# A change to a kernel

A Trainium2 kernel in raw Bass. Each change is traced through the code before it is run; then its result is given, and at the end why.

## The inputs

From the reference program:

~~~python
kernel_name = 'mk_lm_tower_d2_tok_ids256_r4_ddc9a3'
~~~

The reference program's inputs, by name, type and shape:

~~~text
x: int32 [32, 512]
L0_tok_token_W: float32 [128, 64]
L0_tok_pe: float32 [128, 64]
L0_attn_Wq: float32 [64, 64]
L0_attn_Wk: float32 [64, 64]
L0_ffn_route_id: int32 [64]
L0_ffn_Wi: float32 [128, 64]
L0_ffn_bi: float32 [128]
L0_ffn_Wr: float32 [2, 16, 128, 128]
L0_ffn_br: float32 [2, 16, 128]
L0_ffn_Ws: float32 [2, 1, 128, 128]
L0_ffn_bs: float32 [2, 1, 128]
L0_ffn_Wo: float32 [64, 128]
L0_ffn_bo: float32 [64]
L1_attn_Wq: float32 [64, 64]
L1_attn_bq: float32 [64]
L1_attn_Wk: float32 [64, 64]
L1_attn_bk: float32 [64]
L1_attn_Wv: float32 [64, 64]
L1_attn_bv: float32 [64]
L1_attn_Wo: float32 [64, 64]
L1_attn_bo: float32 [64]
L1_ffn_Wg: float32 [64, 8]
L1_ffn_bg: float32 [8]
L1_ffn_W1: float32 [8, 64, 128]
L1_ffn_b1: float32 [8, 128]
L1_ffn_W2: float32 [8, 128, 64]
L1_ffn_b2: float32 [8, 64]
~~~

## The kernel

This version passes the check below. Parts that the changes do not touch are left out, as marked.

~~~python
from contextlib import ExitStack
import numpy as np
import concourse.bass as bass
from concourse import mybir
F32 = mybir.dt.float32
F32R = mybir.dt.float32r
BF16 = mybir.dt.bfloat16
I32 = mybir.dt.int32
ALU = mybir.AluOpType
ACT = mybir.ActivationFunctionType
AX = mybir.AxisListType.X
P = 128
NSEQ, SEQ, D = 32, 512, 64
NT = SEQ // P
HID = 128
# ... lines 16 to 23 left out
SCALE = D ** -0.5
GROUP = SEQ * NSEQ // 64
NG = SEQ // GROUP
WROW = HID + 1
# ... lines 28 to 41 left out
class NormSignals:
    def __init__(self, sem, tag):
        self.xh_done = sem(f"{tag}_xh_done")
        self.sqsum_ready = sem(f"{tag}_sqsum_ready")
        self.sum_ready = sem(f"{tag}_sum_ready")
        self.xc_ready = sem(f"{tag}_xc_ready")
        self.sq_ready = sem(f"{tag}_sq_ready")
        self.var_ready = sem(f"{tag}_var_ready")
# ... lines 50 to 52 left out
        self.h_done = sem(f"{tag}_h_done")
class AttentionSignals(NormSignals):
    def __init__(self, sem, tag):
        super().__init__(sem, tag)
        self.k2_ready = sem(f"{tag}_k2_ready")
        self.v_ready = sem(f"{tag}_v_ready")
        self.q_ps = sem(f"{tag}_q_ps")
        self.qh_ready = sem(f"{tag}_qh_ready")
        self.ql_ready = sem(f"{tag}_ql_ready")
        self.s_ps = sem(f"{tag}_s_ps")
        self.max_ready = sem(f"{tag}_max_ready")
        self.m_ps = sem(f"{tag}_m_ps")
        self.m_ready = sem(f"{tag}_m_ready")
# ... lines 66 to 73 stand in the diff
        self.v_ps = sem(f"{tag}_v_ps")
        self.vh_done = sem(f"{tag}_vh_done")
class RoutedSignals(NormSignals):
    def __init__(self, sem, tag):
        super().__init__(sem, tag)
        self.wc_ready = sem(f"{tag}_wc_ready")
        self.wi_ps = sem(f"{tag}_wi_ps")
        self.h0_ready = sem(f"{tag}_h0_ready")
        self.l0_ps = sem(f"{tag}_l0_ps")
        self.h1_ready = sem(f"{tag}_h1_ready")
        self.l1_ps = sem(f"{tag}_l1_ps")
        self.h2_ready = sem(f"{tag}_h2_ready")
        self.o_ps = sem(f"{tag}_o_ps")
        self.ot_ready = sem(f"{tag}_ot_ready")
        self.back_ps = sem(f"{tag}_back_ps")
class MixtureSignals(NormSignals):
    def __init__(self, sem, tag):
# ... lines 91 to 104 left out
        self.o_ps = sem(f"{tag}_o_ps")
        self.ot_ready = sem(f"{tag}_ot_ready")
        self.back_ps = sem(f"{tag}_back_ps")
def sweep(eng, body, first=4, last=NSEQ - 4):
    for i in range(first):
        body(i, i % 2)
    with eng.Fori(first // 2, last // 2) as pair:
        body(pair * 2, 0)
        body(pair * 2 + 1, 1)
    for i in range(last, NSEQ):
        body(i, i % 2)
def known(i):
    return isinstance(i, int)
def has(i):
    return not known(i) or i < NSEQ
def tower_kernel(nc, tokens, route, pack, experts, out, pos_dram):
    at, width = columns()
    n_split = at[SPLIT[-1][0]][1]
    with ExitStack() as ctx:
        def sb(name, shape, dt=F32):
            return ctx.enter_context(nc.sbuf_tensor(name, shape, dt))
        def ps(name):
            return ctx.enter_context(nc.psum_tensor(name, [P, 512], F32))
        def sem(name):
            return ctx.enter_context(nc.semaphore(name))
# ... lines 130 to 133 left out
        WR = sb("WR", [P, 2, NG, NLAY0 * WROW])
        WS = sb("WS", [P, NLAY0 * WROW])
        WC = sb("WC", [P, 2, NG, NLAY0 * WROW])
        AH = sb("AH", [P, P], F32R)
        AL = sb("AL", [P, P], F32R)
        VHL = sb("VHL", [P, 2 * D], F32R)
        B2 = sb("B2", [P, 2 * D], F32R)
        GHL = sb("GHL", [P, 2 * NEXP1], F32R)
        T3 = sb("T3", [P, 2, 3, D], BF16)
        rest = sb("rest", [P, 2, D])
        VB = sb("VB", [P, D])
        IR = sb("IR", [P, P], F32R)
        half = sb("half", [P, NT])
        ninv = sb("ninv", [P, NT])
        route_sb = sb("route_sb", [1, NSEQ * NG], I32)
        tk = sb("tk", [P, NSEQ * NT], I32)
        sc = [sb(f"sc{k}", [P, NSEQ * NT]) for k in range(8)]
        posb = sb("posb", [NSEQ, 2, LOAD, SEQ])
        OH = sb("OH", [P, 2, SEQ], BF16)
# ... lines 153 to 159 stand in the diff
        X2 = sb("X2", [P, 2, SEQ], F32R)
        KS = sb("KS", [P, 2, SEQ], F32R)
        K2 = sb("K2", [P, 2, SEQ], F32R)
        QH = sb("QH", [P, 2, SEQ], F32R)
        Q2 = sb("Q2", [P, 2, SEQ], F32R)
        V1 = sb("V1", [P, 2, NT, D + 1])
        PT = sb("PT", [P, 2, NT, SEQ])
        nmax = sb("nmax", [P, 2, NT], F32R)
        rec = sb("rec", [P, NT])
        ON = sb("ON", [P, NT, D])
        OT = sb("OT", [P, 2, SEQ])
        F0 = sb("F0", [P, 2, SEQ])
        F1 = sb("F1", [P, 2, SEQ])
        F2 = sb("F2", [P, 2, SEQ])
        idb = PT[:, :, :, :].bitcast(I32)
        G = PT[:, :, :, :].rearrange("p a t n -> p (a t) n")
        GH = sb("GH", [P, NEXP1, SEQ], F32R)
        GL = sb("GL", [P, NEXP1, SEQ], F32R)
# ... lines 178 to 182 left out
        MK = sb("MK", [P, NT, P])
        bank = [ps(f"bank{k}") for k in range(8)]
# ... lines 185 to 187 left out
        def wh(name, rows=P):
            a, b = at[name]
            return WH[0:rows, a:b]
        def wl(name, rows=P):
            a, b = at[name]
            return WL[0:rows, a:b]
        def f32(ap):
            return ap.bitcast(F32)
        def hb(i):
            return H[:, bass.ds(i, 1), :, :].rearrange("p a t d -> p (a t) d")
        def over(ap, n):
            return ap.unsqueeze(2).to_broadcast([P, NT, n])
# ... lines 200 to 206 stand in the diff
        a0, a1 = AttentionSignals(sem, "a0"), AttentionSignals(sem, "a1")
        f0, f1 = RoutedSignals(sem, "f0"), MixtureSignals(sem, "f1")
        block = ctx.enter_context(nc.Block())
        @block.sync
        def _(sp):
            sp.dma_start(tk[:, :].rearrange("p (s t) -> p s t", t=NT),
                         tokens.rearrange("s (p t) -> p s t", t=NT)).then_inc(tok_in, 16)
            sp.dma_start(W[:, :], pack).then_inc(pack_in, 16)
            sp.dma_start(route_sb[:, :], route).then_inc(route_in, 16)
            sp.wait_ge(parts_ready, 1)
            sp.dma_start(pos_dram.rearrange("s (p t) -> p s t", t=NT),
                         sc[7][:, :].rearrange("p (s t) -> p s t", t=NT)).then_inc(pos_out, 16)
# ... lines 219 to 234 left out
                    sp.dma_start(WR[:, par, g, :],
                                 experts[bass.ds(expert, 1), :, :].rearrange("a p n -> p (a n)"))\
                        .then_inc(routed_in[par], 16)
            sp.wait_ge(route_in, 16)
            sweep(sp, load_experts)
            out_rows = out.rearrange("b (p t) d -> p b (t d)", t=NT)
            def store(i, par):
                sp.wait_ge(f1.h_done, i + 1)
                sp.dma_start(out_rows[:, bass.ds(i, 1), :],
                             H[:, bass.ds(i, 1), :, :].rearrange("p a t d -> p a (t d)")).then_inc(stored, 16)
            sweep(sp, store)
            sp.wait_ge(stored, 16 * NSEQ)
# ... lines 247 to 254 stand in the diff
            pl.memset(f32(K2[:, :, :]), 1.0).then_inc(consts_set, 1)
# ... lines 256 to 316 stand in the diff
            sc_ = nc.scalar
            def embed(i, par):
                act.wait_ge(emb_ready, i + 1)
                sc_.activation(hb(i), bank[par][:, 0:NT * D].rearrange("p (t d) -> p t d", t=NT),
                               ACT.Copy).then_inc(h0_ready, 1)
            sweep(act, embed)
            def evac_x(s, i, par):
                act.wait_ge(s.xt_ready, i + 1)
                if s is a0 and (not known(i) or i >= 2):
                    act.wait_ge(s.st_ps, i * NT - 4)
                sc_.activation(X2[:, par, :], bank[0][:, :], ACT.Copy).then_inc(s.x2_ready, 1)
            def evac_o(s, src, rows, i, par):
                if s is f1:
                    act.wait_ge(s.down_ps, i * NEXP1 + NEXP1)
                else:
                    act.wait_ge(s.o_ps, i + 1)
                if not known(i) or i >= 2:
                    act.wait_ge(s.back_ps, i - 1)
                if s is f0:
                    ins = sc_.activation(OT[0:rows, par, :], src[0:rows, :], ACT.Identity, bias=w("bo0", D))
                else:
                    ins = sc_.activation(OT[0:rows, par, :], src[0:rows, :], ACT.Copy)
                ins.then_inc(s.ot_ready, 1)
            def attention(s, layer):
                def evac_q(i, par):
                    act.wait_ge(s.q_ps, i + 1)
                    if layer == 0:
                        sc_.activation(QH[:, par, :], bank[1][:, :], ACT.Copy).then_inc(s.qh_ready, 1)
                    else:
                        sc_.activation(QH[:, par, :], bank[1][:, :], ACT.Identity,
                                       bias=w("bq")).then_inc(s.qh_ready, 1)
                        act.wait_ge(s.k_ps, i + 1)
                        sc_.activation(KS[:, par, :], bank[3][:, :], ACT.Identity,
                                       bias=w("bk")).then_inc(s.kh_ready, 1)
                evac_x(s, 0, 0)
# ... lines 352 to 359 stand in the diff
                        evac_q(i + 1, 1 - par)
                    for kt in range(NT):
                        act.wait_ge(s.st_ps, i * NT + (kt + 1))
                        if kt == 0 and (not known(i) or i >= 2):
                            act.wait_ge(s.o_ps, i - 1)
                        sc_.activation(PT[:, par, kt, :], bank[4 + kt % 2][:, :], ACT.Exp,
                                       scale=SCALE).then_inc(s.e_ready, 1)
# ... lines 367 to 373 stand in the diff
            def ffn0_in(i, par):
                act.wait_ge(f0.wi_ps, i + 1)
                sc_.activation(F0[:, par, :], bank[1][:, :], ACT.Relu, bias=w("bi")).then_inc(f0.h0_ready, 1)
            evac_x(f0, 0, 0)
            ffn0_in(0, 0)
            evac_x(f0, 1, 1)
            def ffn0(i, par):
                if has(i + 2):
                    evac_x(f0, i + 2, par)
                if has(i + 1):
                    ffn0_in(i + 1, 1 - par)
                act.wait_ge(f0.l0_ps, i + 1)
                act.wait_ge(f0.wc_ready, i + 1)
                for g in range(NG):
                    ins = sc_.activation(group(F1[:, par, :], g), group(bank[2][:, :], g), ACT.Relu,
                                         bias=WC[:, par, g, HID:HID + 1])
                ins.then_inc(f0.h1_ready, 1)
                if not known(i) or i >= 2:
                    evac_o(f0, bank[4], D, i - 2, par)
# ... lines 393 to 395 left out
            evac_o(f0, bank[4], D, NSEQ - 2, 0)
            evac_o(f0, bank[4], D, NSEQ - 1, 1)
            act.wait_ge(f0.h_done, NSEQ)
            attention(a1, 1)
            act.wait_ge(a1.h_done, NSEQ)
# ... lines 401 to 416 left out
            def ffn1(i, par):
# ... lines 418 to 420 left out
                if has(i + 1):
                    masks(i + 1, 1 - par)
                if not known(i) or i >= 1:
                    evac_o(f1, bank[6 - par], P, i - 1, 1 - par)
                gelu(i, 6)
                gelu(i, 7)
                if has(i + 2):
                    evac_x(f1, i + 2, par)
            sweep(act, ffn1)
            evac_o(f1, bank[6], P, NSEQ - 1, 1)
        @block.vector
        def _(dve):
            v = nc.vector
            count = [0]
            def link(ins):
                count[0] += 1
                ins.then_inc(dve_chain, 1)
                dve.wait_ge(dve_chain, count[0])
# ... lines 439 to 444 left out
            while dist < NSEQ:
                k = dist * NT
                link(v.tensor_tensor(t0[:, k:], all_pad[:, k:], sep[:, :-k], ALU.mult))
                link(v.tensor_tensor(t1[:, k:], all_pad[:, k:], all_pad[:, :-k], ALU.mult))
# ... lines 449 to 452 left out
            link(v.tensor_tensor(skip[:, NT:], pad[:, NT:], sep[:, :-NT], ALU.mult))
# ... lines 454 to 456 left out
            while dist < NSEQ:
                k = dist * NT
                link(v.tensor_tensor(t0[:, k:], run[:, k:], run[:, :-k], ALU.add))
# ... lines 460 to 463 left out
            link(v.scalar_tensor_tensor(pos, skip, -2.0 * NSEQ, pos, ALU.mult, ALU.add))
# ... lines 465 to 478 left out
            for l in range(NLAY0):
                link(v.tensor_tensor(WS[:, l * WROW:l * WROW + HID], WS[:, l * WROW:l * WROW + HID],
                                     w("ident"), ALU.add))
# ... lines 482 to 498 left out
                if i >= 2:
                    dve.wait_ge(emb_ready, i - 1)
                v.tensor_scalar(OH[:, par, :].rearrange("k (t p) -> k t p", t=NT),
                                idb[:, at_[0], at_[1], :].rearrange("k (p t) -> k t p", t=NT),
                                w("iota"), None, ALU.is_equal).then_inc(oh_ready, 1)
                v.tensor_scalar(OP[:, par, :].rearrange("k (t p) -> k t p", t=NT),
                                posb[:, at_[0], at_[1], :].rearrange("k (p t) -> k t p", t=NT),
                                w("iota", NSEQ), None, ALU.is_equal).then_inc(op_ready, 1)
            for i in range(NSEQ):
                one_hots(i, i % 2)
            def norm_sum(s, i, par):
# ... lines 510 to 521 stand in the diff
                dve.wait_ge(s.xs_ready, i + 1)
                dve.wait_ge(consts_set, CONSTS)
                v.tensor_copy(V1[:, par, :, 0:D], XN[:, par, :, :]).then_inc(s.v_ready, 1)
            def copy_k(s, keys, made, i, par):
                dve.wait_ge(made, i + 1)
                if not known(i) or i >= 2:
                    dve.wait_ge(s.st_ps, i * 4 - 4)
                dve.wait_ge(consts_set, CONSTS)
                v.tensor_copy(K2[0:D, par, :], f32(keys[0:D, par, :])).then_inc(s.k2_ready, 1)
            def attention(s, base, layer):
                keys, made = (X2, s.x2_ready) if layer == 0 else (KS, s.kh_ready)
                def low_parts(i, par):
# ... lines 534 to 538 left out
                    v.scalar_tensor_tensor(Q2[0:D, par, :], bank[1][0:D, :], w("bq", D), f32(QH[0:D, par, :]),
                                           ALU.add, ALU.subtract).then_inc(s.ql_ready, 1)
                    dve.wait_ge(s.kh_ready, i + 1)
                    a = at["bk"][0]
                    v.scalar_tensor_tensor(KS[D:P, par, :], bank[3][D:P, :], W[D:P, a:a + 1],
                                           f32(KS[D:P, par, :]), ALU.add, ALU.subtract).then_inc(s.kl_ready, 1)
                    dve.wait_ge(s.v_ps, i + 1)
                    o = bank[2][:, :].rearrange("p (t a d) -> p t a d", t=NT, a=2)
                    v.tensor_tensor(V1[:, par, :, 0:D], o[:, :, 0, :],
                                    VB[:, :].unsqueeze(1).to_broadcast([P, NT, D]), ALU.add).then_inc(s.vh_done, 1)
                    dve.wait_ge(s.vh_done, i + 1)
                    v.tensor_tensor(V1[:, par, :, 0:D], o[:, :, 1, :], V1[:, par, :, 0:D],
                                    ALU.add).then_inc(s.v_ready, 1)
                def maxima(i, par):
                    for t in range(NT):
                        dve.wait_ge(s.s_ps, i * NT + (t + 1))
# ... lines 555 to 562 stand in the diff
                    v.tensor_tensor(ON[:, :, :], o[:, :, 0:D], over(rec[:, :], D), ALU.mult).then_inc(dve_chain, 1)
# ... lines 564 to 582 stand in the diff
                            copy_v(s, i + 1, 1 - par)
                        copy_k(s, keys, made, i + 1, 1 - par)
                    if has(i + 3):
                        norm_squares(s, i + 3, 1 - par)
                    if not known(i) or i >= 1:
                        finish(i - 1, 1 - par)
                    if has(i + 1):
                        maxima(i + 1, 1 - par)
                sweep(dve, body)
                finish(NSEQ - 1, 1)
            dve.wait_ge(h0_ready, NSEQ)
            attention(a0, count[0], 0)
            dve.wait_ge(a0.h_done, NSEQ)
            base = count[0] + 2 * NSEQ
            def experts_of(i, par):
# ... lines 598 to 602 left out
                for g in range(NG):
                    ins = v.tensor_tensor(WC[:, par, g, :], WR[:, par, g, :], WS[:, :], ALU.add)
                ins.then_inc(f0.wc_ready, 1)
            def group(ap, g):
                return ap.rearrange("k (t g p) -> k g t p", t=NT, g=NG)[:, g, :, :]
            def layer1(i, par):
                dve.wait_ge(f0.l1_ps, i + 1)
                for g in range(NG):
                    ins = v.tensor_scalar(group(F2[:, par, :], g), group(bank[3][:, :], g),
                                          WC[:, par, g, WROW + HID:WROW + HID + 1], 0.0, ALU.add, ALU.max)
                ins.then_inc(f0.h2_ready, 1)
            def add_back(s, i):
                dve.wait_ge(s.back_ps, i + 1)
# ... lines 616 to 627 stand in the diff
                if not known(i) or i >= 1:
                    layer1(i - 1, 1 - par)
                if has(i + 1):
                    experts_of(i + 1, 1 - par)
            sweep(dve, ffn0)
            add_back(f0, NSEQ - 3)
            layer1(NSEQ - 1, 1)
            add_back(f0, NSEQ - 2)
            add_back(f0, NSEQ - 1)
            dve.wait_ge(f0.h_done, NSEQ)
            attention(a1, base, 1)
            dve.wait_ge(a1.h_done, NSEQ)
            GATE = 2 * NT + 4
            link_base = base + 2 * NSEQ
            v.memset(g16[:, :, :], NONE).then_inc(dve_chain, 1)
            dve.wait_ge(dve_chain, link_base + 1)
            base1 = link_base + 1
            def gate_sum(i):
# ... lines 646 to 648 left out
                v.tensor_tensor(gs[:, :, :], o[:, :, 0, :],
                                w("bg").unsqueeze(1).to_broadcast([P, NT, NEXP1]), ALU.add).then_inc(dve_chain, 1)
                dve.wait_ge(dve_chain, c + 1)
                v.tensor_tensor(g16[:, :, 0:NEXP1], o[:, :, 1, :], gs[:, :, :], ALU.add).then_inc(dve_chain, 1)
            def gate_sort(i, meanwhile):
                dve.wait_ge(dve_chain, base1 + i * GATE + 2)
                meanwhile()
                for t in range(NT):
                    v.max(top[:, t, :], g16[:, t, 0:NEXP1]).then_inc(dve_chain, 1)
            def gate_choose(i, meanwhile):
                c = base1 + i * GATE
                dve.wait_ge(dve_chain, c + 2 + NT)
                v.memset(top[:, :, TOPK:], NONE).then_inc(dve_chain, 1)
                dve.wait_ge(dve_chain, c + 3 + NT)
                meanwhile()
                for t in range(NT):
                    v.match_replace(took[:, t, :], top[:, t, :], g16[:, t, :], TAKEN).then_inc(dve_chain, 1)
            def gate_masks(i):
                c = base1 + i * GATE
                dve.wait_ge(dve_chain, c + 3 + 2 * NT)
                if not known(i) or i >= 1:
                    dve.wait_ge(f1.mt_ps, i)
                v.tensor_scalar(MK[:, :, D:D + NEXP1], took[:, :, 0:NEXP1], TAKEN / 2, -1.0,
                                ALU.is_lt, ALU.mult).then_inc(dve_chain, 1)
# ... lines 673 to 679 left out
                v.tensor_copy(K2[0:D, par, :], f32(X2[0:D, par, :])).then_inc(f1.xh_ready, 1)
            def high(i, e):
                dve.wait_ge(f1.gelu_ready, i * NEXP1 + (e + 1))
                if not known(i) or i >= 1:
                    dve.wait_ge(f1.down_ps, i * NEXP1 + (e - 7))
                v.tensor_copy(GH[:, e, :], G[:, e, :]).then_inc(f1.high_ready, 1)
            def low(i, e):
                dve.wait_ge(f1.high_ready, i * NEXP1 + (e + 1))
                v.tensor_tensor(GL[:, e, :], G[:, e, :], f32(GH[:, e, :]), ALU.subtract).then_inc(f1.low_dve, 1)
            def add_halves(i):
                dve.wait_ge(f1.back_ps, i + 1)
                o = bank[7][:, :].rearrange("p (t d) -> p t d", t=NT)
# ... lines 692 to 708 stand in the diff
                if has(i + 1):
                    gate_sum(i + 1)
                low(i, 0)
                if has(i + 1):
                    gate_sort(i + 1, lambda: high(i, 1))
                else:
                    high(i, 1)
                if has(i + 1):
                    gate_choose(i + 1, lambda: high(i, 2))
                else:
                    high(i, 2)
                low(i, 2)
                if has(i + 1):
                    gate_masks(i + 1)
                high(i, 3)
                if has(i + 1):
                    copy_xh(i + 1, 1 - par)
                high(i, 4)
                if has(i + 3):
                    norm_squares(f1, i + 3, 1 - par)
# ... lines 729 to 737 left out
        def _(pe):
            mm = nc.tensor.matmul
            pe.wait_ge(pack_in, 16)
            mm(bank[5][:, 0:P], w("wq0", D), w("wk0", D), start=True, stop=True)
            mm(bank[6][:, 0:D], w("wv", D), w("wo1", D), start=True, stop=True)
            mm(bank[7][:, 0:D], w("bvc", D + 1), w("wo1", D + 1), start=True, stop=True).then_inc(prod_ready, 1)
            pe.wait_ge(consts_set, CONSTS)
            def embed(i, par):
# ... lines 746 to 749 left out
                for t in range(NT):
                    o = bank[par][:, t * D:(t + 1) * D]
                    cols = slice(t * P, (t + 1) * P)
                    for k in range(3):
                        mm(o, OH[:, par, cols], T3[:, 0, k, :], start=(k == 0), stop=False)
                        last = mm(o, OP[:, par, cols], T3[0:NSEQ, 1, k, :], start=False, stop=(k == 2))
                last.then_inc(emb_ready, 1)
            sweep(pe, embed)
            def turn(s, i, par):
                pe.wait_ge(s.xs_ready, i + 1)
                for t in range(NT):
                    last = nc.tensor.transpose(bank[0][:, t * P:(t + 1) * P], f32(XS[:, par, t, :]), w("ident"))
                last.then_inc(s.xt_ready, 1)
            def turn_back(s, i, par):
                pe.wait_ge(s.ot_ready, i + 1)
                if not known(i) or i >= 1:
                    pe.wait_ge(s.h_done, i)
                for t in range(NT):
                    last = nc.tensor.transpose(bank[7][:, t * P:(t + 1) * P], OT[:, par, t * P:(t + 1) * P],
                                               w("ident"))
                last.then_inc(s.back_ps, 1)
            def attention(s, layer):
                keys = X2 if layer == 0 else KS
                def project(i, par):
# ... lines 774 to 777 left out
                    mm(bank[1][:, :], hi, X2[:, par, :], start=True, stop=False)
                    mm(bank[1][:, :], lo, X2[:, par, :], start=False, stop=True).then_inc(s.q_ps, 1)
# ... lines 780 to 783 left out
                    mm(bank[3][:, :], wh("wk1"), X2[:, par, :], start=True, stop=False)
                    mm(bank[3][:, :], wl("wk1"), X2[:, par, :], start=False, stop=True).then_inc(s.k_ps, 1)
                    for t in range(NT):
                        last = mm(bank[2][:, t * P:(t + 1) * P], X2[:, par, t * P:(t + 1) * P], VHL[:, :],
                                  start=True, stop=True)
                    last.then_inc(s.v_ps, 1)
                def scores_for_max(i, par, t):
                    if t == 0:
                        pe.wait_ge(s.qh_ready, i + 1)
                        if layer == 1:
                            pe.wait_ge(s.kl_ready, i + 1)
                            pe.wait_ge(s.v_ready, i + 1)
                    if t >= 2:
                        pe.wait_ge(s.max_ready, i * NT + (t - 1))
                    elif not known(i) or i >= 1:
                        pe.wait_ge(s.max_ready, i * NT + (t - 1))
                    mm(bank[2 + t % 2][:, :], QH[:, par, t * P:(t + 1) * P], keys[:, par, :],
                       start=True, stop=True).then_inc(s.s_ps, 1)
                def spread_max(i, par):
# ... lines 803 to 810 stand in the diff
                    last.then_inc(s.m_ps, 1)
                def scores(i, par, kt):
                    if kt == 0:
                        pe.wait_ge(s.m_ready, i + 1)
                        pe.wait_ge(s.ql_ready, i + 1)
                        pe.wait_ge(s.k2_ready, i + 1)
                    if kt >= 2 or not known(i) or i >= 1:
                        pe.wait_ge(s.e_ready, i * NT + (kt - 1))
                    cols = slice(kt * P, (kt + 1) * P)
# ... lines 820 to 834 stand in the diff
                turn(s, 1, 1)
# ... lines 836 to 865 stand in the diff
            pe.wait_ge(a0.h_done, NSEQ)
            def group(ap, g):
                return ap.rearrange("k (t g p) -> k g t p", t=NT, g=NG)[:, g, :, :]
            def enter0(i, par):
                pe.wait_ge(f0.x2_ready, i + 1)
                if not known(i) or i >= 1:
                    pe.wait_ge(f0.h0_ready, i)
                mm(bank[1][:, :], wh("wi"), X2[:, par, :], start=True, stop=False)
                mm(bank[1][:, :], wl("wi"), X2[:, par, :], start=False, stop=True).then_inc(f0.wi_ps, 1)
            def routed(i, par, l):
                src, dst, done = (F0, bank[2], f0.l0_ps) if l == 0 else (F1, bank[3], f0.l1_ps)
# ... lines 877 to 885 left out
                for g in range(NG):
                    last = mm(group(dst[:, :], g), WC[:, par, g, l * WROW:l * WROW + HID],
                              group(src[:, par, :], g), start=True, stop=True)
                last.then_inc(done, 1)
            def leave0(i, par):
                pe.wait_ge(f0.h2_ready, i + 1)
                if not known(i) or i >= 1:
                    pe.wait_ge(f0.ot_ready, i)
                mm(bank[4][0:D, :], w("wo0"), F2[:, par, :], start=True, stop=True).then_inc(f0.o_ps, 1)
# ... lines 895 to 897 left out
            def ffn0(i, par):
                if has(i + 2):
                    pe.wait_ge(f0.x2_ready, i + 2)
                    turn(f0, i + 2, par)
                if has(i + 1):
# ... lines 903 to 905 left out
                if not known(i) or i >= 3:
                    turn_back(f0, i - 3, 1 - par)
# ... lines 908 to 911 left out
            turn_back(f0, NSEQ - 3, 1)
            leave0(NSEQ - 2, 0)
            routed(NSEQ - 1, 1, 1)
            turn_back(f0, NSEQ - 2, 0)
            leave0(NSEQ - 1, 1)
            turn_back(f0, NSEQ - 1, 1)
            pe.wait_ge(f0.h_done, NSEQ)
            attention(a1, 1)
            pe.wait_ge(a1.h_done, NSEQ)
            def gate_scores(i, par):
# ... lines 922 to 924 left out
                for t in range(NT):
                    last = mm(bank[1][:, t * 2 * NEXP1:(t + 1) * 2 * NEXP1], X2[:, par, t * P:(t + 1) * P],
                              GHL[:, :], start=True, stop=True)
                last.then_inc(f1.g_ps, 1)
            def turn_masks(i, par):
# ... lines 930 to 932 left out
                for t in range(NT):
                    last = nc.tensor.transpose(bank[2][:, t * P:(t + 1) * P], MK[:, t, :], w("ident"))
                last.then_inc(f1.mt_ps, 1)
            def up(i, par, e):
# ... lines 937 to 945 left out
                mm(o, WH[:, a:a + HID], X2[:, par, :], start=True, stop=False)
                mm(o, WL[0:D + 2 * NEXP1, a:a + HID], K2[0:D + 2 * NEXP1, par, :], start=False, stop=True)\
                    .then_inc(f1.u_ps, 1)
            def down_bias(i, par):
                if not known(i) or i >= 2:
                    pe.wait_ge(f1.ot_ready, i - 1)
                rows = D + 2 * NEXP1
                mm(bank[5 + par][:, :], B2[0:rows, :], K2[0:rows, par, :], start=True, stop=False)\
                    .then_inc(f1.b2_ps, 1)
            def down(i, par, e):
# ... lines 956 to 958 left out
                mm(o, W2[:, e, :], GH[:, e, :], start=False, stop=False)
                last = mm(o, W2[:, e, :], GL[:, e, :], start=False, stop=(e == NEXP1 - 1))
                last.then_inc(f1.down_ps, 1)
# ... lines 962 to 965 left out
            def ffn1(i, par):
                for e in range(NEXP1):
# ... lines 968 to 975 left out
                    if e == 0 and has(i + 1):
                        gate_scores(i + 1, 1 - par)
                    if e == 5 and has(i + 1):
                        turn_masks(i + 1, 1 - par)
                    if e == 7 and (not known(i) or i >= 1):
                        turn_back(f1, i - 1, 1 - par)
                if has(i + 2):
# ... lines 983 to 987 left out
            turn_back(f1, NSEQ - 1, 1)
# ... lines 989 to 1055 left out
~~~

## The check

Each version is built for the chip and then run in the instruction-level simulator with its race detector on. The run must end, and the outputs must be finite and agree with the reference within bounds. A version can fail by a data race, a semaphore race, a deadlock, NaN or inf, wrong values, a read of memory that it has not written, or a refusal by the build. The simulator fills memory that was never written with NaN and refuses most reads of bytes that still belong to an earlier tile.

## Change 1, to the kernel above

~~~diff
--- before.py
+++ after.py
@@ -66,8 +66,6 @@
         self.st_ps = sem(f"{tag}_st_ps")
         self.e_ready = sem(f"{tag}_e_ready")
         self.o_ps = sem(f"{tag}_o_ps")
-        self.ot_ready = sem(f"{tag}_ot_ready")
-        self.back_ps = sem(f"{tag}_back_ps")
         self.k_ps = sem(f"{tag}_k_ps")
         self.kh_ready = sem(f"{tag}_kh_ready")
         self.kl_ready = sem(f"{tag}_kl_ready")
@@ -153,7 +151,7 @@
         OP = sb("OP", [NSEQ, 2, SEQ], BF16)
         stat = sb("stat", [P, 2, 4, NT])
         var = sb("var", [P, NT])
-        XC = sb("XC", [P, NT, D])
+        XC = sb("XC", [P, 2, NT, D])
         SQ = sb("SQ", [P, NT, D])
         XN = sb("XN", [P, 2, NT, D])
         XS = sb("XS", [P, 2, NT, 2 * D], F32R)
@@ -200,7 +198,8 @@
         tok_in, pack_in, route_in = sem("tok_in"), sem("pack_in"), sem("route_in")
         routed_in = [sem("routed_in0"), sem("routed_in1")]
         pos_out, ids_in, pos_in, stored = sem("pos_out"), [sem("ids_in0"), sem("ids_in1")], [sem("pos_in0"), sem("pos_in1")], sem("stored")
-        dve_chain, pool_chain = sem("dve_chain"), sem("pool_chain")
+        dve_chain = sem("dve_chain")
+        mean_done, sigma_done, xn_done = sem("mean_done"), sem("sigma_done"), sem("xn_done")
         consts_set, parts_ready, prod_ready, prod_read = (
             sem("consts_set"), sem("parts_ready"), sem("prod_ready"), sem("prod_read"))
         oh_ready, op_ready, emb_ready, h0_ready = sem("oh_ready"), sem("op_ready"), sem("emb_ready"), sem("h0_ready")
@@ -247,8 +246,6 @@
         @block.gpsimd
         def _(pool):
             pl = nc.gpsimd
-            def then(ins):
-                ins.then_inc(pool_chain, 1)
             pl.memset(half[:, :], -0.5).then_inc(consts_set, 1)
             pl.memset(ninv[:, :], -1.0 / D).then_inc(consts_set, 1)
             pl.memset(V1[:, :, :, :], 1.0).then_inc(consts_set, 1)
@@ -256,61 +253,60 @@
             pl.memset(MK[:, :, :], 0.0).then_inc(consts_set, 1)
             pl.memset(OT[:, :, :], 0.0).then_inc(consts_set, 1)
             pool.wait_ge(consts_set, CONSTS)
-            STEPS = 3
-            def norm_centre(s, base, i, par):
+            def norm_centre(s, phase, i, par):
                 pool.wait_ge(s.sum_ready, i + 1)
-                c = base + i * STEPS
-                then(pl.tensor_tensor(stat[:, par, 1, :], stat[:, par, 0, :], ninv[:, :], ALU.mult))
-                pool.wait_ge(pool_chain, c + 1)
-                if not known(i) or i >= 1:
-                    pool.wait_ge(s.var_ready, i)
-                pl.tensor_tensor(XC[:, :, :], hb(i), over(stat[:, par, 1, :], D), ALU.add).then_inc(s.xc_ready, 1)
-            def norm_scale(s, base, i, par):
-                c = base + i * STEPS + 1
+                pl.tensor_tensor(stat[:, par, 1, :], stat[:, par, 0, :], ninv[:, :], ALU.mult).then_inc(mean_done, 1)
+                pool.wait_ge(mean_done, phase * NSEQ + i + 1)
+                if not known(i) or i >= 2:
+                    pool.wait_ge(s.var_ready, i - 1)
+                pl.tensor_tensor(XC[:, par, :, :], hb(i), over(stat[:, par, 1, :], D), ALU.add)\
+                    .then_inc(s.xc_ready, 1)
+            def norm_scale(s, phase, i, par):
                 pool.wait_ge(s.var_ready, i + 1)
-                then(pl.tensor_tensor(stat[:, par, 3, :], stat[:, par, 2, :], half[:, :], ALU.pow))
-                pool.wait_ge(pool_chain, c + 1)
+                pl.tensor_tensor(stat[:, par, 3, :], stat[:, par, 2, :], half[:, :], ALU.pow).then_inc(sigma_done, 1)
+                pool.wait_ge(sigma_done, phase * NSEQ + i + 1)
                 scale = over(stat[:, par, 3, :], D)
-                then(pl.tensor_tensor(XN[:, par, :, :], XC[:, :, :], scale, ALU.mult))
+                pl.tensor_tensor(XN[:, par, :, :], XC[:, par, :, :], scale, ALU.mult).then_inc(xn_done, 1)
                 if not known(i) or i >= 2:
                     pool.wait_ge(s.xt_ready, i - 1)
-                pl.tensor_tensor(XS[:, par, :, 0:D], XC[:, :, :], scale, ALU.mult).then_inc(s.xh_done, 1)
-                pool.wait_ge(pool_chain, c + 2)
+                pl.tensor_tensor(XS[:, par, :, 0:D], XC[:, par, :, :], scale, ALU.mult).then_inc(s.xh_done, 1)
+                pool.wait_ge(xn_done, phase * NSEQ + i + 1)
                 pool.wait_ge(s.xh_done, i + 1)
                 pl.tensor_tensor(XS[:, par, :, D:2 * D], XN[:, par, :, :], f32(XS[:, par, :, 0:D]),
                                  ALU.subtract).then_inc(s.xs_ready, 1)
-            def norm(s, base, i, par):
-                norm_centre(s, base, i, par)
-                norm_scale(s, base, i, par)
-            def norms(s, base):
+            def first_norms(s, phase):
+                norm_centre(s, phase, 0, 0)
                 for i in range(3):
-                    norm(s, base, i, i % 2)
+                    norm_centre(s, phase, i + 1, 1 - i % 2)
+                    norm_scale(s, phase, i, i % 2)
+            def norms(s, phase):
+                first_norms(s, phase)
                 def body(i, par):
+                    if has(i + 4):
+                        norm_centre(s, phase, i + 4, par)
                     if has(i + 3):
-                        norm(s, base, i + 3, 1 - par)
+                        norm_scale(s, phase, i + 3, 1 - par)
                 sweep(pool, body)
             pool.wait_ge(h0_ready, NSEQ)
             norms(a0, 0)
             pool.wait_ge(a0.h_done, NSEQ)
-            norms(f0, NSEQ * STEPS)
+            norms(f0, 1)
             pool.wait_ge(f0.h_done, NSEQ)
-            norms(a1, 2 * NSEQ * STEPS)
+            norms(a1, 2)
             pool.wait_ge(a1.h_done, NSEQ)
-            base = 3 * NSEQ * STEPS
-            for i in range(3):
-                norm(f1, base, i, i % 2)
+            first_norms(f1, 3)
             def low(i, e):
                 pool.wait_ge(f1.high_ready, i * NEXP1 + (e + 1))
                 pl.tensor_tensor(GL[:, e, :], G[:, e, :], f32(GH[:, e, :]), ALU.subtract).then_inc(f1.low_pool, 1)
             def ffn1(i, par):
-                if has(i + 3):
-                    norm_centre(f1, base, i + 3, 1 - par)
+                if has(i + 4):
+                    norm_centre(f1, 3, i + 4, par)
                 low(i, 1)
                 low(i, 3)
                 low(i, 5)
                 low(i, 7)
                 if has(i + 3):
-                    norm_scale(f1, base, i + 3, 1 - par)
+                    norm_scale(f1, 3, i + 3, 1 - par)
             sweep(pool, ffn1)
         @block.scalar
         def _(act):
@@ -352,8 +348,6 @@
                 evac_q(0, 0)
                 evac_x(s, 1, 1)
                 def body(i, par):
-                    if not known(i) or i >= 1:
-                        evac_o(s, bank[6], D + 1, i - 1, 1 - par)
                     act.wait_ge(s.m_ps, i + 1)
                     sc_.activation(Q2[D:D + 1, par, :], bank[7][D:D + 1, :], ACT.Copy).then_inc(s.m_ready, 1)
                     if has(i + 1):
@@ -367,7 +361,6 @@
                     if has(i + 2):
                         evac_x(s, i + 2, par)
                 sweep(act, body)
-                evac_o(s, bank[6], D + 1, NSEQ - 1, 1)
             act.wait_ge(pack_in, 16)
             attention(a0, 0)
             act.wait_ge(a0.h_done, NSEQ)
@@ -510,12 +503,17 @@
                 v.tensor_reduce(stat[:, par, 0, :], hb(i), axis=AX, op=ALU.add).then_inc(s.sum_ready, 1)
             def norm_squares(s, i, par):
                 dve.wait_ge(s.xc_ready, i + 1)
-                v.tensor_tensor(SQ[:, :, :], XC[:, :, :], XC[:, :, :], ALU.mult).then_inc(s.sq_ready, 1)
+                v.tensor_tensor(SQ[:, :, :], XC[:, par, :, :], XC[:, par, :, :], ALU.mult).then_inc(s.sq_ready, 1)
                 dve.wait_ge(s.sq_ready, i + 1)
                 v.tensor_reduce(var[:, :], SQ[:, :, :], axis=AX, op=ALU.add).then_inc(s.sqsum_ready, 1)
                 dve.wait_ge(s.sqsum_ready, i + 1)
                 v.tensor_scalar(stat[:, par, 2, :], var[:, :], 1.0 / D, EPS, ALU.mult, ALU.add)\
                     .then_inc(s.var_ready, 1)
+            def first_norms(s):
+                norm_sum(s, 0, 0)
+                for i in range(3):
+                    norm_sum(s, i + 1, 1 - i % 2)
+                    norm_squares(s, i, i % 2)
             def copy_v(s, i, par):
                 if not known(i) or i >= 2:
                     dve.wait_ge(s.o_ps, i - 1)
@@ -555,8 +553,8 @@
                         v.tensor_reduce(nmax[:, par, t:t + 1], bank[2 + t % 2][:, :], axis=AX, op=ALU.max,
                                         negate=True).then_inc(s.max_ready, 1)
                 def finish(i, par):
-                    o = bank[7][:, :].rearrange("p (t d) -> p t d", t=NT)
-                    dve.wait_ge(s.back_ps, i + 1)
+                    o = bank[6][:, :].rearrange("p (t d) -> p t d", t=NT)
+                    dve.wait_ge(s.o_ps, i + 1)
                     c = base + i * 2
                     v.reciprocal(rec[:, :], o[:, :, D]).then_inc(dve_chain, 1)
                     dve.wait_ge(dve_chain, c + 1)
@@ -564,19 +562,20 @@
                     dve.wait_ge(dve_chain, c + 2)
                     v.tensor_tensor(hb(i), hb(i), ON[:, :, :], ALU.add).then_inc(s.h_done, 1)
                 norm_sum(s, 0, 0)
+                norm_sum(s, 1, 1)
                 norm_squares(s, 0, 0)
-                norm_sum(s, 1, 1)
+                norm_sum(s, 2, 0)
                 norm_squares(s, 1, 1)
+                norm_sum(s, 3, 1)
                 low_parts(0, 0)
                 if layer == 0:
                     copy_v(s, 0, 0)
                 copy_k(s, keys, made, 0, 0)
                 maxima(0, 0)
-                norm_sum(s, 2, 0)
                 norm_squares(s, 2, 0)
                 def body(i, par):
-                    if has(i + 3):
-                        norm_sum(s, i + 3, 1 - par)
+                    if has(i + 4):
+                        norm_sum(s, i + 4, par)
                     if has(i + 1):
                         low_parts(i + 1, 1 - par)
                         if layer == 0:
@@ -616,12 +615,11 @@
                 v.tensor_tensor(hb(i), hb(i), bank[7][:, :].rearrange("p (t d) -> p t d", t=NT)[:, :, 0:D],
                                 ALU.add).then_inc(s.h_done, 1)
             experts_of(0, 0)
-            for i in range(3):
-                norm_sum(f0, i, i % 2)
-                norm_squares(f0, i, i % 2)
+            first_norms(f0)
             def ffn0(i, par):
+                if has(i + 4):
+                    norm_sum(f0, i + 4, par)
                 if has(i + 3):
-                    norm_sum(f0, i + 3, 1 - par)
                     norm_squares(f0, i + 3, 1 - par)
                 if not known(i) or i >= 3:
                     add_back(f0, i - 3)
@@ -692,17 +690,15 @@
                 v.tensor_tensor(hb(i), hb(i), o[:, :, 0:D], ALU.add).then_inc(f1.h_half, 1)
                 dve.wait_ge(f1.h_half, i + 1)
                 v.tensor_tensor(hb(i), hb(i), o[:, :, D:2 * D], ALU.add).then_inc(f1.h_done, 1)
-            for i in range(3):
-                norm_sum(f1, i, i % 2)
-                norm_squares(f1, i, i % 2)
+            first_norms(f1)
             copy_xh(0, 0)
             gate_sum(0)
             gate_sort(0, lambda: None)
             gate_choose(0, lambda: None)
             gate_masks(0)
             def ffn1(i, par):
-                if has(i + 3):
-                    norm_sum(f1, i + 3, 1 - par)
+                if has(i + 4):
+                    norm_sum(f1, i + 4, par)
                 if not known(i) or i >= 2:
                     add_halves(i - 2)
                 high(i, 0)
@@ -803,8 +799,6 @@
                     pe.wait_ge(s.max_ready, i * NT + NT)
                     if not known(i) or i >= 1:
                         pe.wait_ge(s.m_ready, i)
-                    if not known(i) or i >= 2:
-                        pe.wait_ge(s.h_done, i - 1)
                     for t in range(NT):
                         last = mm(bank[7][:, t * P:(t + 1) * P], nmax[:, par, t:t + 1].to_broadcast([P, P]),
                                   IR[:, :], start=True, stop=True)
@@ -820,15 +814,16 @@
                     o = bank[4 + kt % 2][:, :]
                     mm(o, keys[:, par, cols], QH[:, par, :], start=True, stop=False)
                     mm(o, K2[0:D + 1, par, cols], Q2[0:D + 1, par, :], start=False, stop=True).then_inc(s.st_ps, 1)
-                def values(i, par, kt):
-                    pe.wait_ge(s.e_ready, i * NT + (kt + 1))
-                    if kt == 0:
+                def values(i, par, t):
+                    if t == 0:
+                        pe.wait_ge(s.e_ready, i * NT + NT)
                         pe.wait_ge(s.v_ready, i + 1)
                         if not known(i) or i >= 1:
-                            pe.wait_ge(s.ot_ready, i)
-                    last = mm(bank[6][0:D + 1, :], V1[:, par, kt, :], PT[:, par, kt, :],
-                              start=(kt == 0), stop=(kt == NT - 1))
-                    if kt == NT - 1:
+                            pe.wait_ge(s.h_done, i)
+                    for kt in range(NT):
+                        last = mm(bank[6][:, t * P:t * P + D + 1], PT[:, par, kt, t * P:(t + 1) * P],
+                                  V1[:, par, kt, :], start=(kt == 0), stop=(kt == NT - 1))
+                    if t == NT - 1:
                         last.then_inc(s.o_ps, 1)
                 turn(s, 0, 0)
                 project(0, 0)
@@ -836,30 +831,32 @@
                 for t in range(NT):
                     scores_for_max(0, 0, t)
                 def body(i, par):
+                    def values_before(t):
+                        if not known(i) or i >= 1:
+                            values(i - 1, 1 - par, t)
+                    def maxima_after(t):
+                        if has(i + 1):
+                            scores_for_max(i + 1, 1 - par, t)
                     spread_max(i, par)
                     if has(i + 1):
                         project(i + 1, 1 - par)
                     if has(i + 2):
                         turn(s, i + 2, par)
+                    values_before(2)
                     scores(i, par, 0)
                     scores(i, par, 1)
-                    if not known(i) or i >= 1:
-                        turn_back(s, i - 1, 1 - par)
+                    values_before(3)
                     scores(i, par, 2)
                     scores(i, par, 3)
-                    if has(i + 1):
-                        scores_for_max(i + 1, 1 - par, 0)
-                        scores_for_max(i + 1, 1 - par, 1)
+                    maxima_after(0)
+                    maxima_after(1)
                     values(i, par, 0)
-                    if has(i + 1):
-                        scores_for_max(i + 1, 1 - par, 2)
+                    maxima_after(2)
+                    maxima_after(3)
                     values(i, par, 1)
-                    if has(i + 1):
-                        scores_for_max(i + 1, 1 - par, 3)
-                    values(i, par, 2)
-                    values(i, par, 3)
                 sweep(pe, body)
-                turn_back(s, NSEQ - 1, 1)
+                values(NSEQ - 1, 1, 2)
+                values(NSEQ - 1, 1, 3)
             pe.wait_ge(prod_read, 1)
             pe.wait_ge(h0_ready, NSEQ)
             attention(a0, 0)
~~~

### Trace

1. The diff in order.
   - `AttentionSignals` loses `ot_ready` and `back_ps`.
   - `XC` grows from [P, NT, D] to [P, 2, NT, D].
   - `pool_chain` becomes `mean_done`, `sigma_done` and `xn_done`.
   - Pool: `norm_centre` runs four sequences ahead and `norm_scale` three, with phases 0 to 3.
   - ACT: `evac_o` leaves attention.
   - DVE: `norm_squares` indexes `XC` by parity; a new `first_norms`; `norm_sum` moves to i+4; `finish` reads bank 6 on `o_ps`.
   - PE: `spread_max` drops its `h_done` wait; `values` uses `PT` as stationary and `V1` as moving, with output in bank 6 at `t*P:t*P+D+1`; values 2 and 3 of i-1 move into body i; `turn_back` leaves attention.

2. Space: `XC` gains NT*D*4 = 1024 bytes per partition. That is small and likely fits; no sum is made here.

3. Removed names: does anything in attention still use `ot_ready` or `back_ps`? `evac_o(s, bank[6], ...)`, `turn_back(s, ...)` and the old `finish` wait are all gone. The remaining calls pass f0 or f1, whose classes still define both. No stale use is printed.

4. Pool counts. `mean_done` waits for `phase * NSEQ + i + 1`. Centres: `first_norms` does 0 to 3, and bodies 0 to 27 do 4 to 31, which makes 32 per phase. Scales: 0 to 2, then 3 to 31 from bodies 0 to 28, also 32. In phase 1 the first wait is 33, met by exactly the 33rd increment. The loop half of `sweep` ends at i = 27, where i+4 = 31, so the symbolic `has` is safe.

5. Is `XC[:, par]` overwritten too early? Centre 2 waits `var_ready` 1, so the square of sequence 0 has read slot 0. Pool's own readers of slot 0 are in scale 0, which comes first in `first_norms` and waits on `xn_done` 1 and `xh_done` 1. Middle trip, body 10: centre 14 waits `var_ready` 13, and scale 12 ended in body 9. Last, body 27: centre 31 waits `var_ready` 30, and scale 29 was in body 26. Each pair is ordered.

6. Is `stat` safe with the new lead?
   - Row 0: `norm_sum` has no wait of its own. Sum 4 (body 0) follows `norm_squares` 2, which waited `xc_ready` 3, so centre 2 has read row 0.
   - Row 1: centre i+4 comes after scale i+2, whose `var_ready` i+3 wait implies that the add of i+2 ended.
   - Row 2: squares i+3 waits `xc_ready` i+4, and centre i+3 stands after scale i+1, which waited `sigma_done`.
   
   The three rows close.

7. Does the start of attention deadlock? DVE runs sum 0, sum 1, squares 0, sum 2, squares 1, sum 3, then `low_parts(0, 0)`. Pool runs centre 0, centre 1, scale 0, centre 2, scale 1, centre 3, and stops at scale 2 on `var_ready` 3. By then `xs_ready` is 2, enough for `turn` 0 and 1 and `project(0, 0)`. The maxima of sequence 0 then proceed and squares 2 releases scale 2. In body i, `values(i, par, 0)` waits `h_done` i from `finish(i - 1)`, which waits `o_ps` i from `values_before(3)` earlier on PE. There is no cycle.

8. New matmul operands: stationary `PT[:, par, kt, t*P:(t+1)*P]` is [128,128] and moving `V1[:, par, kt, :]` is [128,65], both F32. The output is [128,65] at columns 0, 128, 256 and 384, inside one 2 KiB bank. The result is tokens by channels, the layout that `finish` splits into `o[:, :, 0:D]` and `o[:, :, D]`. Each t group ends before the next one's `start`. The Trainium skill's PSUM page says `first_mm` clears written bits and not data, so the finished groups survive.

9. Bank 6 reuse: PE writes group 0 of i after `h_done` i, which follows the last read by `finish(i - 1)`. For i = 0 in a0, `prod_read` comes first; in a1 the f0 phase used bank 4 for its output. Bank 7 in attention is now read only by ACT's row copy, covered by `m_ready` i.

10. `PT` reuse: ACT's first exponential of i waits `o_ps` i-1, which now counts the last group of i-2, issued in PE body i-1. This closes.

11. `V1` reuse in layer 0: `copy_v(s, i + 1, ...)` waits `o_ps` for its i minus 1, so the write for i+1 waits `o_ps` i, meaning values of i-1 are complete. This closes with an explicit line.

12. `V1` reuse in layer 1: what orders the write in `low_parts(i + 1, 1 - par)` behind the reads in `values(i - 1, 1 - par, t)`? Both address `V1[:, 1 - par]`. The printed writer lines are `dve.wait_ge(s.v_ps, i + 1)`, then `v.tensor_tensor(V1[:, par, :, 0:D], o[:, :, 0, :], ...).then_inc(s.vh_done, 1)`, and a second write after `vh_done`. No `o_ps` wait stands there.

13. Before the change, all four value steps of i-1 were issued in PE body i-1, ahead of `project(i + 1)` in body i. The skill's TensorE page says matmuls complete in program order, so `v_ps` i+2 implied those reads were over. Now body i issues `project(i + 1, 1 - par)`, then `turn`, then `values_before(2)`, two scores, then `values_before(3)`. The `v_ps` increment precedes the reads.

14. Numbers for i = 1 in a1: `project(2, 0)` raises `v_ps` to 3. DVE in body 1 runs `low_parts(2, 0)`, passes `v_ps` 3 and writes `V1[:, 0]`. PE has still to issue `values(0, 0, 2)` and `values(0, 0, 3)`, each reading `V1[:, 0, kt, :]` for kt 0 to 3. Same for i = 15: the write is for 16, with groups 2 and 3 of 14 pending. In body 30, `low_parts(31, 1)` meets groups 2 and 3 of 29. The tail calls for 31 have no later writer.

15. Could another wait close it? DVE's nearest earlier one is `finish(i - 2)` in body i-1, with `o_ps` i-1, which covers values of i-2 only. `finish(i - 1)`, with `o_ps` i, comes after `low_parts(i + 1)` in the body. `qh_ready` i+2 and `kh_ready` i+2 descend from `q_ps` and `k_ps`, raised in the same `project`, also before the reads. From the other side, `scores(i, par, 0)` waits `ql_ready` i+1 and `k2_ready` i+1, not the DVE work for i+1. `v_ready` i+2 is waited only in `maxima_after(0)`, after the reads. Lines 534 to 538, at the head of `low_parts`, are left out; the diff does not touch them, and no printed line orders the pair.

16. Weighing: the pool pipeline, bank 6 layout and counts hold. The unordered pair on `V1` in a1 recurs from i = 1 on. The writer and the reader are on different engines with only `v_ps` between them, and it fires too early. The forecast is a race report on `V1` in the second attention; wrong values would be its later effect.

Verdict before the run: it fails with a data race (chance of passing: 9 in 100).

### Result

The version failed with a data race.

~~~text
RaceCondition: Single-core race (core 0)
WRITE(V1) without proper synchronization with prior op READ(V1) which is PE instruction #2548, but this WRITE is only synchronized with PE instructions through #2535.
Prior Instruction I-5632 :  PE Matmult out=[dt.float32@bank6_set+384:[[512, 128], [1, 65]]] in=[dt.float32@V1_set:[[520, 128], [1, 65]], dt.float32@PT_set+384:[[4096, 128], [1, 128]]] start_tensor_calc=True stop_tensor_calc=False tile_size=(128, 128) tile_position=(0, 0) 
Current Instruction I-3169 : DVE TensorTensor wait:S[a1_v_ps]>=3 out=[dt.float32@V1_set:[[520, 128], [65, 4], [1, 64]]] in=[dt.float32@bank2_set:[[512, 128], [128, 4], [1, 64]], dt.float32@VB_set:[[64, 128], [0, 4], [1, 64]]] op=AluOpType.add  update:S[a1_vh_done]++1
~~~

## Trying a fix

Step 14 of the trace found it: the DVE write on a1_v_ps>=3 is low_parts(2, 0). It is synchronized through PE #2535 only, while PE #2548, values(0, 0, 3) at bank6+384, reads V1. The write needs the o_ps wait that copy_v has.

~~~diff
--- before.py
+++ after.py
@@ -541,4 +541,6 @@
                     v.scalar_tensor_tensor(KS[D:P, par, :], bank[3][D:P, :], W[D:P, a:a + 1],
                                            f32(KS[D:P, par, :]), ALU.add, ALU.subtract).then_inc(s.kl_ready, 1)
+                    if not known(i) or i >= 2:
+                        dve.wait_ge(s.o_ps, i - 1)
                     dve.wait_ge(s.v_ps, i + 1)
                     o = bank[2][:, :].rearrange("p (t a d) -> p t a d", t=NT, a=2)
~~~

For sequence 2 the wait is o_ps 1, raised by the last matmul of values(0, 0, 3), so both V1 reads end first. The risk is a cycle: PE reaches values_before(3) of body i on maxima, keys and norms made in DVE body i-1 and on ACT's rows, none behind the new wait. Layer 0 already waits so in copy_v. No count or space changes; a fault hidden later in a1 or f1 remains possible. Chance of passing: 90 in 100.

The patched version passed the check.

The run confirms that the `o_ps` wait before layer 1's V1 writes removes the race and adds no deadlock; the patched version was not run on a chip. It cures the fault and keeps the change whole. It gives up an overlap: DVE's V1 refill, and the DVE work after it, now wait for the last value group of the sequence two before the one refilled. Layer 0's `copy_v` already waited so.

## Why change 1 failed

A semaphore wait orders DVE only behind the PE work up to the increment that it waits for; the message shows this. Before the change, that increment stood after the reads, in PE's program order. A chip would be exposed too: DVE and PE run independently, and PE can stall on `xs_ready` in `turn`, between `project(2, 0)` and the reads, while DVE writes, mixing sequence 2's values into sequence 0 (not run).

The trace in hindsight. The forecast was right, and steps 12 to 14 decided it; group 3 of sequence 0 is one of the two groups that step 14 lists. Two statements in step 15 are false. DVE's nearest earlier wait on PE is not in `finish(i - 2)`: `maxima(i)`, later in body i-1, waits for `s_ps`, whose last increment there comes from `scores_for_max(i, par, 3)`, which PE issues before groups 2 and 3 of i-1, so it does not close the pair. And `v_ready` i+2 is not waited only in `maxima_after(0)`, since `values(i + 1, 1 - par, 0)` in body i+1 waits for it too. That wait also comes after the reads, so the conclusion stands. Step 15 left lines 534 to 538 at the head of `low_parts` open; the failing run settles that they hold no wait that orders this pair, and the patched version passes with the wait added below them.

To carry over. When part of a consumer's reads is moved past the instruction whose semaphore increment lets another engine refill the buffer, check every writer of that buffer: here layer 0's `copy_v` waited on `o_ps`, while layer 1's `low_parts` relied on `v_ps` and PE issue order.
